# A change to a kernel

A Trainium2 kernel in raw Bass. Each change is traced through the code before it is run; then its result is given, and at the end why.

## The inputs

From the reference program:

~~~python
kernel_name = 'mk_dlrm_tower_d1_rec_r8_e531a7'
~~~

The reference program's inputs, by name, type and shape:

~~~text
dense_ctx: float32 [512, 16]
ids: int32 [512, 39]
tbl_0: float32 [1250, 16]
tbl_1: float32 [12500, 16]
tbl_2: float32 [1250, 16]
tbl_3: float32 [1000, 16]
tbl_4: float32 [125000, 16]
tbl_5: float32 [1000, 16]
tbl_6: float32 [12500, 16]
tbl_7: float32 [12500, 16]
tbl_8: float32 [1000, 16]
tbl_9: float32 [1250, 16]
tbl_10: float32 [12500, 16]
tbl_11: float32 [1250, 16]
tbl_12: float32 [1000, 16]
tbl_13: float32 [1250, 16]
tbl_14: float32 [1000, 16]
tbl_15: float32 [1000, 16]
tbl_16: float32 [12500, 16]
tbl_17: float32 [1250, 16]
tbl_18: float32 [12500, 16]
tbl_19: float32 [1250, 16]
tbl_20: float32 [125000, 16]
tbl_21: float32 [1000, 16]
tbl_22: float32 [1000, 16]
tbl_23: float32 [12500, 16]
tbl_24: float32 [1000, 16]
tbl_25: float32 [1250, 16]
tbl_26: float32 [1250, 16]
tbl_27: float32 [1250, 16]
tbl_28: float32 [12500, 16]
tbl_29: float32 [12500, 16]
tbl_30: float32 [12500, 16]
tbl_31: float32 [125000, 16]
tbl_32: float32 [12500, 16]
tbl_33: float32 [12500, 16]
tbl_34: float32 [12500, 16]
tbl_35: float32 [125000, 16]
tbl_36: float32 [1000, 16]
tbl_37: float32 [125000, 16]
tbl_38: float32 [12500, 16]
W_top1: float32 [400, 512]
b_top1: float32 [512]
W_top2: float32 [512, 256]
b_top2: float32 [256]
W_top3: float32 [256, 1]
L0_rec_f0: float32 [1521, 128]
L0_rec_f1: float32 [4992, 128]
L0_rec_f2: float32 [4992, 128]
~~~

## The kernel

This version passes the check below.

~~~python
from contextlib import ExitStack
import numpy as np
import concourse.bass as bass
from concourse import mybir
F32 = mybir.dt.float32
F32R = mybir.dt.float32r
I32 = mybir.dt.int32
ALU = mybir.AluOpType
ACT = mybir.ActivationFunctionType
AX_X = mybir.AxisListType.X
B = 512
F = 39
D = 16
M = 128
P = 128
FEATURES = 3 * M + 16
H1, H2 = 512, 256
COLS = 512
BLK = 8
GROUPS = B // P
TPG = 4
TILES = GROUPS * TPG
NBLK = COLS // P
LO = 64
FS = F + 1
SPT = B // TILES
SMALL = 34
ROWS = 1
CHUNKS = 12500
QUADS = ((0, 1, 2, 3), (5, 6, 7, 8), (9, 10, 11, 12), (13, 14, 15, 16), (17, 18, 19, 36),
         (21, 22, 23, 24), (25, 26, 27, 28), (29, 30, 38), (32, 33, 34))
SINGLES = (4, 20, 31, 35, 37)
TURNED = 20
GATHER_AHEAD = 14
FG = 10
ROT = 4
SPLIT = 4
C0 = 7
TURNS = F // 2 + 1
SEL_REP = 0
SEL_A = FG
SEL_B = FG + 1
NSEL = FG + 1 + C0
SEL_COLS = NSEL * P + FS
Z_RING = 4
FPB = 4
BANKS = 10
SLOTS = NBLK * BANKS
BLOCKS = TILES * NBLK
RING = 4
BY_ACT = (0, 3, 6)
FOLD_AT = 8
THIRD_AT = 2
X2_AT = 4
B_STEP = 4
FIRST_B_AT = 4
HIGH_LAG = 2
LOW_LAG = 3
CONTRACT_LAG = 8
X1_AT = 34
FIRST_X1_AT = 37
S_LAG = 18
LAST_BLOCKS = (TILES * SLOTS - 2 - S_LAG) // BANKS + 1
ROWS_AT = 33
THREE_AT = 38
FIRST_THREE_AT = 2
DIAG_AT = (1, 2, 4, 5, 7, 8, 10, 11)
L3_AT = 10
L3_SLOTS = 122
H1_AT = 137
H2_AT = 143
Y_AT = 149
W1_CUTS = (0, 8, 16, 24, 32, F)
FIRST_CUTS = 3
def runs(fields):
    found = []
    for i, f in enumerate(fields):
        if found and found[-1][1] + found[-1][2] == f:
            found[-1][2] += 1
        else:
            found.append([i, f, 1])
    return [(i, f, n, (f, F + f) if f < TURNED else (f,)) for i, f, n in found]
STORES = sum(len(at) for q in QUADS for _, _, _, at in runs(q)) + sum(2 if f < TURNED else 1 for f in SINGLES)
def fields_of(j):
    return range(FPB * j, min(FPB * j + FPB, F))
def by_act(n):
    return n % BANKS in BY_ACT
def act_banks(n):
    return n // BANKS * len(BY_ACT) + sum(1 for j in BY_ACT if j <= n % BANKS)
def dve_terms(n):
    per_block = sum(len(fields_of(j)) for j in range(BANKS) if j not in BY_ACT)
    return n // BANKS * per_block + sum(len(fields_of(j)) for j in range(n % BANKS + 1) if j not in BY_ACT)
def turns(c):
    return min(3, TURNS - 3 * c)
def depth(c):
    return F * turns(c)
def chunk_at(u, s, lag):
    c = s - lag - (FIRST_B_AT if u == 1 else 0)
    return c // B_STEP if u < TILES and c >= 0 and c % B_STEP == 0 and c // B_STEP < C0 else None
def x1_at(u):
    return FIRST_X1_AT if u == 1 else X1_AT
def low_by_dve(n):
    return n in (0, 1, 3, 5)
def lows(n, dve):
    return sum(1 for m in range(n + 1) if low_by_dve(m) == dve)
def s_block_at(t, s):
    k = t * SLOTS + s - S_LAG
    return k // BANKS if k >= 0 and k % BANKS == 0 else None
def small_fields(tables):
    return [f for f in range(F) if tables[f].shape[0] <= CHUNKS * ROWS]
def gathers_of(u):
    g, q = u // TPG + 1, u % TPG
    cuts = (0, 0, 0, 3, len(SINGLES))
    singles = [(True, g, i) for i in range(cuts[q], cuts[q + 1])] if g < GROUPS else []
    return singles + [(False, u, i) for i in range(len(QUADS))]
def gathers_at(t, s):
    found = []
    for u in range(max(2, t + 1), min(t + 4, TILES)):
        first = max(0, (u - 2) * SLOTS - GATHER_AHEAD)
        last = (u - 1) * SLOTS - GATHER_AHEAD
        x = t * SLOTS + s - first
        if 0 <= x < last - first:
            items = gathers_of(u)
            found += items[len(items) * x // (last - first):len(items) * (x + 1) // (last - first)]
    return found
def cross_network(nc, ids, ids_small, row_numbers, small_tables, tables, w0a, w0b, w1, w1_w, w2, wt1, bt1, wt2, bt2, wt3, dense_t, selectors, identity, mask8, out):
    with ExitStack() as ctx:
        def sb(name, shape, dt=F32):
            return ctx.enter_context(nc.sbuf_tensor(name, shape, dt))
        def ps(name, shape):
            return ctx.enter_context(nc.psum_tensor(name, shape, F32))
        def sem(name):
            return ctx.enter_context(nc.semaphore(name))
        w1_hi = sb("w1_hi", [P, F, M], F32R)
        w1_lo = sb("w1_lo", [P, F, M], F32R)
        w0_hi = sb("w0_hi", [P, C0, M], F32R)
        w0_lo = sb("w0_lo", [P, C0, M], F32R)
        w2_sb = sb("w2_sb", [P, F, M])
        wt1_sb = sb("wt1_sb", [P, 4, H1])
        wt2_sb = sb("wt2_sb", [P, H1 // P, H2])
        wt3_sb = sb("wt3_sb", [P, H2 // P])
        bt1_sb = sb("bt1_sb", [P, H1 // P])
        bt2_sb = sb("bt2_sb", [P, H2 // P])
        ident = sb("ident", [P, P])
        mask_sb = sb("mask_sb", [P, BLK])
        ids_sb = sb("ids_sb", [P, GROUPS, F], I32)
        ids_four = sb("ids_four", [P, TILES, F], I32)
        quad_rows = sb("quad_rows", [P, TILES, len(QUADS)], I32)
        emb_quads = sb("emb_quads", [P, 2, len(QUADS), D])
        emb_singles = sb("emb_singles", [P, 2, len(SINGLES), D])
        x0_three = sb("x0_three", [P, 2, COLS])
        x0_rows = sb("x0_rows", [P, 2, NBLK, FS])
        z = sb("z", [P, C0, COLS])
        z_parts = sb("z_parts", [P, 2, Z_RING, COLS], F32R)
        z_hi, z_lo = z_parts[:, 0], z_parts[:, 1]
        x1_parts = sb("x1_parts", [P, 2, 2, COLS], F32R)
        x1_hi, x1_lo = x1_parts[:, 0], x1_parts[:, 1]
        scaled = sb("scaled", [P, 2, len(BY_ACT), FPB * M])
        sum4 = sb("sum4", [P, FPB * M])
        x2_sb = sb("x2_sb", [P, 2, M])
        diag = sb("diag", [P, 2, NBLK, BLK, FS])
        s_sb = sb("s_sb", [P, 2, FS, P])
        r1_sb = sb("r1_sb", [P, 2, P])
        r2_sb = sb("r2_sb", [P, P])
        r3_sb = sb("r3_sb", [P, P])
        dense_sb = sb("dense_sb", [16, B])
        h1_sb = sb("h1_sb", [P, H1 // P, P])
        h2_sb = sb("h2_sb", [P, H2 // P, P])
        y_sb = sb("y_sb", [1, B])
        w1_raw = s_sb[:, 0, 0:F, :]
        w0a_raw = s_sb[:, 1, 0:C0, :]
        w0b_raw = s_sb[:, 1, C0:2 * C0, :]
        w0_raw = s_sb[:, 1, 2 * C0:3 * C0, :]
        x0_dram = nc.dram_tensor("x0_turned", [TILES, F + TURNED, COLS], F32).ap()
        y2 = [ps(f"y2_{i}", [P, COLS]) for i in range(RING)]
        acc0 = ps("acc0", [P, COLS])
        side = ps("side", [P, COLS])
        late = ps("late", [P, COLS])
        three_ps = ps("three_ps", [P, COLS])
        ids_in = sem("ids_in")
        four_ids_in = sem("four_ids_in")
        rest_ids_in = sem("rest_ids_in")
        quads_first = sem("quads_first")
        quads_rest = sem("quads_rest")
        weights_in = sem("weights_in")
        w1_in = sem("w1_in")
        top_in = sem("top_in")
        w2_in = sem("w2_in")
        blank = sem("blank")
        mask_in = sem("mask_in")
        no_diag = sem("no_diag")
        w0_sum = sem("w0_sum")
        w0_hi_in = sem("w0_hi_in")
        w0_lo_in = sem("w0_lo_in")
        w1_hi_in = sem("w1_hi_in")
        w1_lo_in = sem("w1_lo_in")
        singles_in = [sem(f"singles_in_{i}") for i in range(GROUPS)]
        quad_in = [[sem(f"quad_in_{i}_{j}") for j in range(2)] for i in range(len(QUADS))]
        stored = [sem(f"stored_{i}") for i in range(2)]
        three_in = [sem(f"three_in_{i}") for i in range(2)]
        three_up = sem("three_up")
        a_in = [sem(f"a_in_{i}") for i in range(C0)]
        rows_t = sem("rows_t")
        rows_in = sem("rows_in")
        prod = sem("prod")
        z_hi_in = sem("z_hi_in")
        z_lo_in = sem("z_lo_in")
        z_lo_dve = sem("z_lo_dve")
        z_done = sem("z_done")
        x1_hi_in = sem("x1_hi_in")
        x1_lo_in = sem("x1_lo_in")
        r1_in = sem("r1_in")
        y_ready = sem("y_ready")
        terms_in = sem("terms_in")
        y_act = sem("y_act")
        four_in = sem("four_in")
        x2_in = sem("x2_in")
        diag_in = sem("diag_in")
        s_ready = sem("s_ready")
        s_in = sem("s_in")
        r3_ready = sem("r3_ready")
        r3_in = sem("r3_in")
        h1_ready = sem("h1_ready")
        h1_in = sem("h1_in")
        h2_ready = sem("h2_ready")
        h2_in = sem("h2_in")
        o_ready = sem("o_ready")
        o_in = sem("o_in")
        y_out = sem("y_out")
        small = small_fields(tables)
        packed = small_tables.rearrange("r s c d -> (r s c) d")
        def rounds(c, u):
            return 16 * turns(c) * (u + 1)
        def turned_rows(queue, u, c):
            for r in range(turns(c)):
                shift = 3 * c + r
                queue.dma_start(z[F * r:F * r + F, c, :], x0_dram[u, shift:shift + F, :]).then_inc(a_in[c], 16)
        def load_filter(queue, a):
            for j in range(4):
                r, n = (a - j) % 4, (F - j + 3) // 4
                queue.dma_start(w1_raw[32 * a:32 * a + 32, j:F:4, :],
                                w1[32 * j:32 * j + 32, r:SPLIT * (n - 1) + r + 1:SPLIT, :]).then_inc(w1_in, 16)
        block = ctx.enter_context(nc.Block())
        @block.sync
        def _(sp):
            def store_singles(u):
                g, q = u // TPG, u % TPG
                sp.wait_ge(singles_in[g], 16 * len(SINGLES))
                for i, f in enumerate(SINGLES):
                    for at in (f, F + f)[:2 if f < TURNED else 1]:
                        sp.dma_start(x0_dram[u, at, :].rearrange("(b d) -> b d", d=D),
                                     emb_singles[SPT * q:SPT * (q + 1), g % 2, i, :]).then_inc(stored[u % 2], 16)
            def store_quad(u, i):
                sp.wait_ge(quad_in[i][u % 2], 16 * (u // 2 + 1))
                for j, f, n, rows in runs(QUADS[i]):
                    for at in rows:
                        sp.dma_start(x0_dram[u, at:at + n, :].rearrange("f (b d) -> (f b) d", d=D),
                                     emb_quads[SPT * j:SPT * (j + n), u % 2, i, :]).then_inc(stored[u % 2], 16)
            def three(u):
                if u >= 2:
                    sp.wait_ge(three_up, u - 1)
                    sp.wait_ge(rows_t, u - 1)
                for r in range(3):
                    sp.dma_start(x0_three[F * r:F * r + F, u % 2, :], x0_dram[u, 0:F, :]).then_inc(three_in[u % 2], 16)
            sp.dma_start(ids_sb[:, 0, :], ids[0:P, :]).then_inc(ids_in, 16)
            for j in range(4):
                sp.dma_start(ids_four[32 * j:32 * j + 32, 0, :], ids[0:SPT, :]).then_inc(four_ids_in, 16)
            sp.dma_start(ident[:, :], identity[:, 0:P]).then_inc(weights_in, 16)
            load_filter(sp, 0)
            sp.dma_start(ids_sb[:, 1:GROUPS, :], ids[P:B, :].rearrange("(g p) f -> p g f", p=P)).then_inc(rest_ids_in, 16)
            for j in range(4):
                sp.dma_start(ids_four[32 * j:32 * j + 32, 1:TILES, :],
                             ids[SPT:B, :].rearrange("(t p) f -> p t f", p=SPT)).then_inc(rest_ids_in, 16)
            sp.dma_start(w0a_raw, w0a).then_inc(weights_in, 16)
            sp.dma_start(w0b_raw, w0b).then_inc(weights_in, 16)
            for u in range(TILES):
                store_singles(u)
                for i in range(len(QUADS)):
                    store_quad(u, i)
                sp.wait_ge(stored[u % 2], 16 * STORES * (u // 2 + 1))
                three(u)
                for c in range(C0):
                    if u == 0 and c % 2 == 0:
                        continue
                    if u > 0:
                        n = C0 * (u - 1) + c
                        if low_by_dve(n):
                            sp.wait_ge(z_lo_dve, lows(n, True))
                        else:
                            sp.wait_ge(z_lo_in, lows(n, False))
                    turned_rows(sp, u, c)
                if u == 1:
                    sp.dma_start(w2_sb[:, :, :], w2).then_inc(w2_in, 16)
                    sp.dma_start(wt1_sb[:, 0:3, :], wt1[0:3 * P, :].rearrange("(c p) n -> p c n", p=P)).then_inc(top_in, 16)
                    sp.dma_start(wt1_sb[0:16, 3, :], wt1[3 * P:FEATURES, :]).then_inc(top_in, 16)
                    sp.dma_start(wt2_sb[:, :, :], wt2.rearrange("(c p) n -> p c n", p=P)).then_inc(top_in, 16)
                    sp.dma_start(wt3_sb[:, :], wt3).then_inc(top_in, 16)
                    sp.dma_start(bt1_sb[:, :], bt1).then_inc(top_in, 16)
                    sp.dma_start(bt2_sb[:, :], bt2).then_inc(top_in, 16)
                    sp.dma_start(dense_sb[:, :], dense_t).then_inc(top_in, 16)
            sp.wait_ge(o_in, GROUPS)
            sp.dma_start(out.rearrange("b o -> o b"), y_sb[:, :]).then_inc(y_out, 16)
            sp.wait_ge(y_out, 16)
        @block.gpsimd
        def _(pool):
            def single(g, i):
                f = SINGLES[i]
                if g >= 2 and i == 0:
                    pool.wait_ge(stored[0], 16 * STORES * (2 * (g - 1)))
                    pool.wait_ge(stored[1], 16 * STORES * (2 * (g - 1)))
                pool.indirect_dma_start(
                    out=emb_singles[:, g % 2, i, :], out_offset=None, in_=tables[f][:, :],
                    in_offset=bass.IndirectOffsetOnAxis(ap=ids_sb[:, g, f:f + 1], axis=0),
                ).then_inc(singles_in[g], 16)
            def quad(u, i):
                n = len(QUADS[i])
                if u >= 2 and i == 0:
                    pool.wait_ge(stored[u % 2], 16 * STORES * (u // 2))
                pool.indirect_dma_start(
                    out=emb_quads[0:SPT * n, u % 2, i, :], out_offset=None, in_=packed,
                    in_offset=bass.IndirectOffsetOnAxis(ap=quad_rows[0:SPT * n, u, i:i + 1], axis=0),
                ).then_inc(quad_in[i][u % 2], 16)
            def low_part(u, c):
                n = C0 * u + c
                pool.wait_ge(z_hi_in, n + 1)
                if n >= Z_RING:
                    pool.wait_ge(z_done, n - Z_RING + 1)
                k = depth(c)
                pool.tensor_tensor(z_lo[0:k, n % Z_RING, :], z[0:k, c, :], z_hi[0:k, n % Z_RING, :].bitcast(F32),
                                   ALU.subtract).then_inc(z_lo_in, 1)
            def fold_two(k):
                pool.wait_ge(terms_in, dve_terms(BANKS * k + BY_ACT[2] - 1))
                if k > 0:
                    pool.wait_ge(x2_in, k)
                pool.tensor_tensor(sum4[:, :], scaled[:, k % 2, 0, :], scaled[:, k % 2, 1, :],
                                   ALU.add).then_inc(four_in, 1)
            def fold_three(k):
                pool.wait_ge(terms_in, dve_terms(BANKS * k + BANKS - 1))
                pool.wait_ge(four_in, 2 * k + 1)
                pool.tensor_tensor(sum4[:, :], sum4[:, :], scaled[:, k % 2, 2, :], ALU.add).then_inc(four_in, 1)
            pool.wait_ge(ids_in, 16)
            for i in range(len(SINGLES)):
                single(0, i)
            pool.wait_ge(quads_first, 1)
            for i in range(len(QUADS)):
                quad(0, i)
            pool.wait_ge(rest_ids_in, 80)
            pool.wait_ge(quads_rest, 1)
            for i in range(4):
                quad(1, i)
            low_part(0, 2)
            quad(1, 4)
            low_part(0, 4)
            quad(1, 5)
            low_part(0, 6)
            for i in range(6, len(QUADS)):
                quad(1, i)
            for t in range(TILES):
                for s in range(SLOTS):
                    k, j = NBLK * t + s // BANKS, s % BANKS
                    c = chunk_at(t + 1, s, LOW_LAG)
                    if c is not None:
                        low_part(t + 1, c)
                    if j == FOLD_AT:
                        fold_two(k)
                    if j == THIRD_AT and k > 0:
                        fold_three(k - 1)
                    for alone, a, i in gathers_at(t, s):
                        if alone:
                            single(a, i)
                        else:
                            quad(a, i)
            fold_three(BLOCKS - 1)
        @block.scalar
        def _(act):
            def copy(dst, src):
                return act.activation(dst, src, ACT.Copy)
            def rows(u):
                act.wait_ge(rows_t, u + 1)
                if u >= 2:
                    act.wait_ge(terms_in, dve_terms(SLOTS * (u - 1) - 1))
                copy(x0_rows[:, u % 2, :, 0:F],
                     side[:, 0:NBLK * F].rearrange("p (k f) -> p k f", f=F)).then_inc(rows_in, 1)
            def spread_rows(t, b):
                at = slice(32 * (b // 2), 32 * (b // 2) + 32)
                if b == 0:
                    act.wait_ge(rows_in, t + 1)
                    if t >= 2:
                        act.wait_ge(s_ready, NBLK * (t - 1))
                act.activation(diag[at, t % 2, :, b, :], x0_rows[at, t % 2, :, :], ACT.Copy,
                               scale=mask_sb[at, b:b + 1]).then_inc(diag_in, 1)
            def three(u):
                act.wait_ge(three_in[u % 2], 48 * (u // 2 + 1))
                if u > 0:
                    act.wait_ge(prod, C0 * u)
                copy(three_ps[0:3 * F, :], x0_three[0:3 * F, u % 2, :]).then_inc(three_up, 1)
            def high_part(u, c):
                n = C0 * u + c
                act.wait_ge(prod, n + 1)
                if n >= Z_RING:
                    act.wait_ge(z_done, n - Z_RING + 1)
                k = depth(c)
                copy(z_hi[0:k, n % Z_RING, :], z[0:k, c, :]).then_inc(z_hi_in, 1)
            def x1_high(u):
                act.wait_ge(z_done, C0 * u + C0)
                if u >= 2:
                    act.wait_ge(y_ready, SLOTS * (u - 1))
                copy(x1_hi[:, u % 2, :], acc0[:, :]).then_inc(x1_hi_in, 1)
            def scale_bank(n):
                k, j = n // BANKS, n % BANKS
                t = k // NBLK
                act.wait_ge(y_ready, n + 1)
                if j == BY_ACT[0] and k >= 2:
                    act.wait_ge(four_in, 2 * (k - 1))
                for i, f in enumerate(fields_of(j)):
                    done = act.activation(scaled[:, k % 2, BY_ACT.index(j), i * M:(i + 1) * M],
                                          y2[n % RING][:, i * M:(i + 1) * M], ACT.Copy,
                                          scale=x0_rows[:, t % 2, k % NBLK, f:f + 1])
                done.then_inc(y_act, 1)
            def s_out(k):
                act.wait_ge(s_ready, k + 1)
                g, at = k // (TPG * NBLK), BLK * (k % (TPG * NBLK))
                if at == 0 and g >= 2:
                    act.wait_ge(r3_ready, g - 1)
                copy(s_sb[:, g % 2, :, at:at + BLK],
                     side[:, 0:BLK * FS].rearrange("p (b f) -> p f b", f=FS)).then_inc(s_in, 1)
            def r2_out(g):
                act.wait_ge(s_in, (g + 1) * TPG * NBLK)
                if g > 0:
                    act.wait_ge(h1_ready, g)
                copy(r2_sb[:, :], s_sb[:, g % 2, F, :])
            def r3_out(g):
                act.wait_ge(r3_ready, g + 1)
                copy(r3_sb[:, :], late[:, 0:P]).then_inc(r3_in, 1)
            def h1_out(g):
                act.wait_ge(h1_ready, g + 1)
                for c in range(H1 // P):
                    done = act.activation(h1_sb[:, c, :], late[:, c * P:(c + 1) * P], ACT.Relu, bias=bt1_sb[:, c:c + 1])
                done.then_inc(h1_in, 1)
            def h2_out(g):
                act.wait_ge(h2_ready, g + 1)
                for c in range(H2 // P):
                    done = act.activation(h2_sb[:, c, :], late[:, c * P:(c + 1) * P], ACT.Relu, bias=bt2_sb[:, c:c + 1])
                done.then_inc(h2_in, 1)
            def y_out_of(g):
                act.wait_ge(o_ready, g + 1)
                copy(y_sb[:, g * P:(g + 1) * P], late[0:1, 0:P]).then_inc(o_in, 1)
            act.wait_ge(four_ids_in, 64)
            for a in range(1, 4):
                load_filter(act, a)
            act.wait_ge(w1_in, 256)
            for a, b in zip(W1_CUTS, W1_CUTS[1:]):
                cut = slice(a, b)
                copy(w1_hi[:, cut, :], w1_raw[:, cut, :]).then_inc(w1_hi_in, 1)
            act.wait_ge(w0_sum, 1)
            copy(w0_hi[:, :, :], w0_raw).then_inc(w0_hi_in, 1)
            act.wait_ge(stored[0], 16 * STORES)
            for c in range(0, C0, 2):
                turned_rows(act, 0, c)
            three(0)
            for c in range(C0):
                high_part(0, c)
                if c == 4:
                    rows(0)
            x1_high(0)
            act.wait_ge(mask_in, 1)
            act.wait_ge(blank, 1)
            act.wait_ge(no_diag, 1)
            for t in range(TILES):
                g, q = t // TPG, t % TPG
                for s in range(SLOTS):
                    n = t * SLOTS + s
                    if by_act(n):
                        scale_bank(n)
                    c = chunk_at(t + 1, s, HIGH_LAG)
                    if c is not None:
                        high_part(t + 1, c)
                    if t + 1 < TILES and s == x1_at(t + 1):
                        x1_high(t + 1)
                    k = s_block_at(t, s - 1)
                    if k is not None:
                        s_out(k)
                        if k % (TPG * NBLK) == TPG * NBLK - 1:
                            r2_out(k // (TPG * NBLK))
                    if t + 1 < TILES and s == ROWS_AT + 1:
                        rows(t + 1)
                    if s in DIAG_AT:
                        spread_rows(t, DIAG_AT.index(s))
                    if t == 0 and s == FIRST_THREE_AT:
                        three(1)
                    if t + 2 < TILES and s == THREE_AT:
                        three(t + 2)
                    if g > 0:
                        x = q * SLOTS + s
                        if x == L3_AT + L3_SLOTS:
                            r3_out(g - 1)
                        if x == H1_AT + 4:
                            h1_out(g - 1)
                        if x == H2_AT + 2:
                            h2_out(g - 1)
                        if x == Y_AT + 1:
                            y_out_of(g - 1)
            for k in range(LAST_BLOCKS, BLOCKS):
                s_out(k)
            r2_out(GROUPS - 1)
            r3_out(GROUPS - 1)
            h1_out(GROUPS - 1)
            h2_out(GROUPS - 1)
            y_out_of(GROUPS - 1)
        @block.vector
        def _(dve):
            def quad_numbers(tiles):
                for i, fields in enumerate(QUADS):
                    for j, f in enumerate(fields):
                        at = slice(SPT * j, SPT * j + SPT)
                        done = dve.tensor_scalar(quad_rows[at, tiles, i], ids_four[at, tiles, f],
                                                 small.index(f) * CHUNKS * ROWS, None, ALU.add)
                return done
            def low_part(c):
                dve.wait_ge(z_hi_in, c + 1)
                if c >= Z_RING:
                    dve.wait_ge(z_done, c - Z_RING + 1)
                k = depth(c)
                dve.tensor_tensor(z_lo[0:k, c % Z_RING, :], z[0:k, c, :], z_hi[0:k, c % Z_RING, :].bitcast(F32),
                                  ALU.subtract).then_inc(z_lo_dve, 1)
            def product(u, c):
                if c == 0:
                    dve.wait_ge(three_up, u + 1)
                dve.wait_ge(a_in[c], rounds(c, u))
                k = depth(c)
                dve.tensor_tensor(z[0:k, c, :], z[0:k, c, :], three_ps[0:k, :], ALU.mult).then_inc(prod, 1)
            def x1_low(u):
                dve.wait_ge(x1_hi_in, u + 1)
                if u >= 2:
                    dve.wait_ge(y_ready, SLOTS * (u - 1))
                dve.tensor_tensor(x1_lo[:, u % 2, :], acc0[:, :], x1_hi[:, u % 2, :].bitcast(F32),
                                  ALU.subtract).then_inc(x1_lo_in, 1)
            def sum_x1(u):
                if u >= 2 * TPG and u % TPG == 0:
                    dve.wait_ge(h1_ready, u // TPG - 1)
                at = SPT * (u % TPG)
                dve.tensor_reduce(r1_sb[:, u // TPG % 2, at:at + SPT],
                                  acc0[:, :].rearrange("p (b d) -> p b d", d=D), AX_X, ALU.add).then_inc(r1_in, 1)
            def add_bank(n):
                k, j = n // BANKS, n % BANKS
                t = k // NBLK
                dve.wait_ge(y_ready, n + 1)
                first = dve_terms(n) - len(fields_of(j))
                h = sum(1 for a in BY_ACT if a < j) - 1
                if j == BY_ACT[h] + 1:
                    dve.wait_ge(y_act, act_banks(n - 1))
                for i, f in enumerate(fields_of(j)):
                    x0_f = x0_rows[:, t % 2, k % NBLK, f:f + 1]
                    part = scaled[:, k % 2, h, i * M:(i + 1) * M]
                    if j > BY_ACT[h] + 1:
                        dve.wait_ge(terms_in, first + i - FPB + 1)
                    dve.scalar_tensor_tensor(part, y2[n % RING][:, i * M:(i + 1) * M], x0_f, part,
                                             ALU.mult, ALU.add).then_inc(terms_in, 1)
            def x2_of(k):
                dve.wait_ge(four_in, 2 * k + 2)
                if k >= 2:
                    dve.wait_ge(s_ready, k - 1)
                dve.tensor_reduce(x2_sb[:, k % 2, :], sum4[:, :].rearrange("p (f m) -> p m f", f=FPB),
                                  AX_X, ALU.add).then_inc(x2_in, 1)
            def second_filter_low(i):
                cut = slice(W1_CUTS[i], W1_CUTS[i + 1])
                dve.wait_ge(w1_hi_in, i + 1)
                dve.tensor_tensor(w1_lo[:, cut, :], w1_raw[:, cut, :], w1_hi[:, cut, :].bitcast(F32),
                                  ALU.subtract).then_inc(w1_lo_in, 1)
            dve.memset(x0_rows[:, :, :, F:FS], 1.0).then_inc(blank, 1)
            dve.memset(diag[:, :, :, :, :], 0.0).then_inc(no_diag, 1)
            dve.wait_ge(four_ids_in, 64)
            quad_numbers(slice(0, 1)).then_inc(quads_first, 1)
            dve.wait_ge(rest_ids_in, 80)
            quad_numbers(slice(1, TILES)).then_inc(quads_rest, 1)
            dve.wait_ge(weights_in, 48)
            dve.tensor_reduce(mask_sb[:, :], ident[:, :].rearrange("p (b d) -> p b d", d=D),
                              AX_X, ALU.add).then_inc(mask_in, 1)
            dve.tensor_tensor(w0_raw, w0a_raw, w0b_raw, ALU.add).then_inc(w0_sum, 1)
            dve.wait_ge(w0_hi_in, 1)
            dve.tensor_tensor(w0_lo[:, :, :], w0_raw, w0_hi[:, :, :].bitcast(F32), ALU.subtract).then_inc(w0_lo_in, 1)
            dve.wait_ge(quad_in[len(QUADS) - 1][0], 16)
            for i in range(FIRST_CUTS):
                second_filter_low(i)
            for c in range(C0):
                product(0, c)
                if c > 0 and low_by_dve(c - 1):
                    low_part(c - 1)
            x1_low(0)
            sum_x1(0)
            for i in range(FIRST_CUTS, len(W1_CUTS) - 1):
                second_filter_low(i)
            for t in range(TILES):
                for s in range(SLOTS):
                    n = t * SLOTS + s
                    if not by_act(n):
                        add_bank(n)
                    c = chunk_at(t + 1, s, 0)
                    if c is not None:
                        product(t + 1, c)
                    if t + 1 < TILES and s == x1_at(t + 1) + 1:
                        x1_low(t + 1)
                    if t + 1 < TILES and s == x1_at(t + 1) + 2:
                        sum_x1(t + 1)
                    if s % BANKS == X2_AT and n > BANKS:
                        x2_of(n // BANKS - 1)
            x2_of(BLOCKS - 1)
        @block.tensor
        def _(pe):
            def rows_of(u):
                pe.wait_ge(three_in[u % 2], 48 * (u // 2 + 1))
                for k in range(NBLK):
                    mm = pe.matmul(side[:, k * F:(k + 1) * F], x0_three[0:F, u % 2, k * P:(k + 1) * P],
                                   ident[0:F, 0:F], start=True, stop=True)
                mm.then_inc(rows_t, 1)
            def contract(u, c):
                n = C0 * u + c
                s, k = n % Z_RING, depth(c)
                if c == 0 and u > 0:
                    pe.wait_ge(r1_in, u)
                pe.wait_ge(z_hi_in, n + 1)
                pe.matmul(acc0[:, :], w0_hi[0:k, c, :], z_hi[0:k, s, :], start=c == 0, stop=False)
                pe.matmul(acc0[:, :], w0_lo[0:k, c, :], z_hi[0:k, s, :], start=False, stop=False)
                if low_by_dve(n):
                    pe.wait_ge(z_lo_dve, lows(n, True))
                else:
                    pe.wait_ge(z_lo_in, lows(n, False))
                pe.matmul(acc0[:, :], w0_hi[0:k, c, :], z_lo[0:k, s, :], start=False, stop=c == C0 - 1).then_inc(z_done, 1)
            def layer2(n):
                k, j = n // BANKS, n % BANKS
                t = k // NBLK
                if n >= RING and by_act(n - RING):
                    pe.wait_ge(y_act, act_banks(n - RING))
                elif n >= RING:
                    pe.wait_ge(terms_in, dve_terms(n - RING))
                if n % SLOTS == 0:
                    pe.wait_ge(x1_hi_in, t + 1)
                    pe.wait_ge(x1_lo_in, t + 1)
                f = fields_of(j)
                if n < BANKS:
                    pe.wait_ge(w1_lo_in, sum(1 for at in W1_CUTS[:-1] if at <= f[-1]))
                cols = slice(k % NBLK * P, k % NBLK * P + P)
                dst = y2[n % RING][:, 0:len(f) * M]
                hi = w1_hi[:, f[0]:f[-1] + 1, :].rearrange("p f m -> p (f m)")
                lo = w1_lo[:, f[0]:f[-1] + 1, :].rearrange("p f m -> p (f m)")
                pe.matmul(dst, x1_hi[:, t % 2, cols], hi, start=True, stop=False)
                pe.matmul(dst, x1_hi[:, t % 2, cols], lo, start=False, stop=False)
                pe.matmul(dst, x1_lo[:, t % 2, cols], hi, start=False, stop=True).then_inc(y_ready, 1)
            def s_block(k):
                pe.wait_ge(x2_in, k + 1)
                pe.wait_ge(diag_in, BLK * (k // NBLK + 1))
                pe.matmul(side[:, 0:BLK * FS], x2_sb[:, k % 2, :],
                          diag[:, k // NBLK % 2, k % NBLK, :, :].rearrange("p b f -> p (b f)"),
                          start=True, stop=True).then_inc(s_ready, 1)
            def layer3(g, fields):
                if 0 in fields:
                    pe.wait_ge(s_in, (g + 1) * TPG * NBLK)
                    pe.wait_ge(w2_in, 16)
                    if g > 0:
                        pe.wait_ge(o_in, g)
                for f in fields:
                    mm = pe.matmul(late[:, 0:P], w2_sb[:, f, :], s_sb[:, g % 2, f, :], start=f == 0, stop=f == F - 1)
                    if f == F - 1:
                        mm.then_inc(r3_ready, 1)
            def top1(g, c):
                if c == 0:
                    pe.wait_ge(r3_in, g + 1)
                    pe.wait_ge(r1_in, TPG * (g + 1))
                    pe.wait_ge(top_in, 112)
                cut = slice(c * P, (c + 1) * P)
                for i, x in enumerate((r1_sb[:, g % 2, :], r2_sb[:, :], r3_sb[:, :])):
                    pe.matmul(late[:, cut], wt1_sb[:, i, cut], x, start=i == 0, stop=False)
                mm = pe.matmul(late[:, cut], wt1_sb[0:16, 3, cut], dense_sb[:, g * P:(g + 1) * P], start=False, stop=True)
                if c == H1 // P - 1:
                    mm.then_inc(h1_ready, 1)
            def top2(g, c):
                if c == 0:
                    pe.wait_ge(h1_in, g + 1)
                cut = slice(c * P, (c + 1) * P)
                for i in range(H1 // P):
                    mm = pe.matmul(late[:, cut], wt2_sb[:, i, cut], h1_sb[:, i, :], start=i == 0, stop=i == 3)
                if c == H2 // P - 1:
                    mm.then_inc(h2_ready, 1)
            def top3(g):
                pe.wait_ge(h2_in, g + 1)
                for i in range(H2 // P):
                    mm = pe.matmul(late[0:1, 0:P], wt3_sb[:, i:i + 1], h2_sb[:, i, :], start=i == 0, stop=i == 1)
                mm.then_inc(o_ready, 1)
            def keep_warm(n):
                for _ in range(n):
                    pe.matmul(late[:, :], w0_hi[:, 0, :], w0_hi[:, 0:4, :].rearrange("p c m -> p (c m)"),
                              start=True, stop=True)
            pe.wait_ge(w0_hi_in, 1)
            pe.wait_ge(w0_lo_in, 1)
            pe.wait_ge(weights_in, 48)
            pe.wait_ge(quad_in[6][0], 16)
            keep_warm(30)
            for c in range(C0):
                contract(0, c)
                if c == 4:
                    rows_of(0)
                elif c < C0 - 1:
                    keep_warm(2)
            pe.wait_ge(rows_in, 1)
            pe.wait_ge(w1_hi_in, len(W1_CUTS) - 1)
            for t in range(TILES):
                g, q = t // TPG, t % TPG
                for s in range(SLOTS):
                    layer2(t * SLOTS + s)
                    c = chunk_at(t + 1, s, CONTRACT_LAG)
                    if c is not None:
                        contract(t + 1, c)
                    if t + 1 < TILES and s == ROWS_AT:
                        if t > 0:
                            pe.wait_ge(s_in, NBLK * t + 2)
                        else:
                            pe.wait_ge(s_in, 2)
                        rows_of(t + 1)
                    k = s_block_at(t, s)
                    if k is not None:
                        if t + 1 < TILES and s == S_LAG + 2 * BANKS:
                            pe.wait_ge(rows_in, t + 2)
                        elif k > 0:
                            pe.wait_ge(s_in, k)
                        s_block(k)
                    if g > 0:
                        x = q * SLOTS + s
                        at = x - L3_AT
                        if 0 <= at < L3_SLOTS:
                            fields = range(F * at // L3_SLOTS, F * (at + 1) // L3_SLOTS)
                            if len(fields):
                                layer3(g - 1, fields)
                        if 0 <= x - H1_AT < 4:
                            top1(g - 1, x - H1_AT)
                        if 0 <= x - H2_AT < 2:
                            top2(g - 1, x - H2_AT)
                        if x == Y_AT:
                            top3(g - 1)
            g = GROUPS - 1
            for k in range(LAST_BLOCKS, BLOCKS):
                pe.wait_ge(s_in, k)
                s_block(k)
            layer3(g, range(F))
            for c in range(4):
                top1(g, c)
            for c in range(2):
                top2(g, c)
            top3(g)
def selector_matrices():
    s = np.zeros((F + 1, SEL_COLS), np.float32)
    for g in range(FG):
        for j in range(4):
            if 4 * g + j < F:
                s[4 * g + j, (SEL_REP + g) * P + 32 * j:(SEL_REP + g) * P + 32 * j + 32] = 1.0
    for r in range(3):
        for f in range(F):
            s[f, SEL_A * P + F * r + f] = 1.0
    for c in range(C0):
        for r in range(3):
            if 3 * c + r <= F // 2:
                for f in range(F):
                    s[(f + 3 * c + r) % F, (SEL_B + c) * P + F * r + f] = 1.0
    for f in range(FS):
        s[f, NSEL * P + f] = 1.0
    full = np.zeros((P, SEL_COLS), np.float32)
    full[0:F + 1] = s
    full[LO:LO + F] = s[0:F]
    return full
def kernel(**inputs):
    import concourse.bacc as bacc
    from concourse.bass_utils import run_bass_kernel_spmd
    f0 = np.asarray(inputs["L0_rec_f0"]).reshape(F, F, M)
    f1 = np.asarray(inputs["L0_rec_f1"]).reshape(F, M, M)
    f2 = np.asarray(inputs["L0_rec_f2"]).reshape(F, M, M)
    w0a = np.zeros((P, C0, M), np.float32)
    w0b = np.zeros((P, C0, M), np.float32)
    for c in range(C0):
        for r in range(3):
            shift = 3 * c + r
            if shift <= F // 2:
                f = np.arange(F)
                w0a[F * r:F * r + F, c] = f0[f, (f + shift) % F]
                if shift:
                    w0b[F * r:F * r + F, c] = f0[(f + shift) % F, f]
    w1 = np.zeros((P, FG * SPLIT, M), np.float32)
    w1_w = np.zeros((P, FG, M), np.float32)
    for g in range(FG):
        for j in range(4):
            if 4 * g + j < F:
                for r in range(ROT):
                    at = 32 * ((j + r) % 4)
                    dst = w1[:, SPLIT * g + r] if r < SPLIT else w1_w[:, g]
                    dst[32 * j:32 * j + 32] = f1[4 * g + j, at:at + 32]
    position = np.arange(P)
    tables = [np.asarray(inputs[f"tbl_{f}"]) for f in range(F)]
    small = small_fields(tables)
    small_tables = np.zeros((ROWS, SMALL, CHUNKS, D), np.float32)
    for i, f in enumerate(small):
        small_tables[:, i, 0:tables[f].shape[0] // ROWS] = tables[f].reshape(-1, ROWS, D).transpose(1, 0, 2)
    ids_small = np.ascontiguousarray(np.asarray(inputs["ids"]).T[small, 0:P])
    row_numbers = (np.arange(CHUNKS)[None, :] * ROWS + np.arange(ROWS)[:, None]).astype(np.float32)
    mask8 = (position[:, None] % BLK == np.arange(BLK)[None, :]).astype(np.float32)
    arrays = {
        "ids": np.asarray(inputs["ids"]),
        "ids_small": ids_small, "row_numbers": row_numbers, "small_tables": small_tables,
        **{f"tbl_{f}": np.asarray(inputs[f"tbl_{f}"]) for f in range(F)},
        "w0a": w0a, "w0b": w0b, "w1": w1, "w1_w": w1_w,
        "w2": np.ascontiguousarray(f2.transpose(1, 0, 2)),
        "W_top1": np.asarray(inputs["W_top1"]),
        "b_top1": np.ascontiguousarray(np.asarray(inputs["b_top1"]).reshape(H1 // P, P).T),
        "W_top2": np.asarray(inputs["W_top2"]),
        "b_top2": np.ascontiguousarray(np.asarray(inputs["b_top2"]).reshape(H2 // P, P).T),
        "W_top3": np.ascontiguousarray(np.asarray(inputs["W_top3"]).reshape(H2 // P, P).T),
        "dense_t": np.ascontiguousarray(np.asarray(inputs["dense_ctx"]).T),
        "selectors": selector_matrices(),
        "identity": np.tile(np.eye(P, dtype=np.float32), (1, 2)),
        "mask8": mask8,
    }
    nc = bacc.Bacc("TRN2", target_bir_lowering=False, num_devices=1)
    ap = {name: nc.dram_tensor(f"in_{name}_dram", a.shape, mybir.dt.from_np(a.dtype), kind="ExternalInput").ap()
          for name, a in arrays.items()}
    y = nc.dram_tensor("out_0_dram", (B, 1), F32, kind="ExternalOutput").ap()
    cross_network(nc, ap["ids"], ap["ids_small"], ap["row_numbers"], ap["small_tables"], [ap[f"tbl_{f}"] for f in range(F)], ap["w0a"], ap["w0b"], ap["w1"], ap["w1_w"], ap["w2"],
                  ap["W_top1"], ap["b_top1"], ap["W_top2"], ap["b_top2"], ap["W_top3"], ap["dense_t"],
                  ap["selectors"], ap["identity"], ap["mask8"], y)
    r = run_bass_kernel_spmd(nc, [{f"in_{name}_dram": a for name, a in arrays.items()}], core_ids=[0])
    return r.results[0]["out_0_dram"]
~~~

## The check

Each version is built for the chip and then run in the instruction-level simulator with its race detector on. The run must end, and the outputs must be finite and agree with the reference within bounds. A version can fail by a data race, a semaphore race, a deadlock, NaN or inf, wrong values, a read of memory that it has not written, or a refusal by the build. The simulator fills memory that was never written with NaN and refuses most reads of bytes that still belong to an earlier tile.

## Change 1, to the kernel above

~~~diff
--- before.py
+++ after.py
@@ -17,6 +17,7 @@
 H1, H2 = 512, 256
 COLS = 512
 BLK = 8
+HALF = BLK // 2
 GROUPS = B // P
 TPG = 4
 TILES = GROUPS * TPG
@@ -51,15 +52,15 @@
 BY_ACT = (0, 3, 6)
 FOLD_AT = 8
 THIRD_AT = 2
-X2_AT = 4
+X2_AT = 5
 B_STEP = 4
 FIRST_B_AT = 4
 HIGH_LAG = 2
 LOW_LAG = 3
-CONTRACT_LAG = 8
-X1_AT = 34
-FIRST_X1_AT = 37
-S_LAG = 18
+CONTRACT_LAG = 9
+X1_AT = 35
+FIRST_X1_AT = 38
+S_LAG = 17
 LAST_BLOCKS = (TILES * SLOTS - 2 - S_LAG) // BANKS + 1
 ROWS_AT = 33
 THREE_AT = 38
@@ -106,6 +107,11 @@
 def s_block_at(t, s):
     k = t * SLOTS + s - S_LAG
     return k // BANKS if k >= 0 and k % BANKS == 0 else None
+def second_half(k):
+    t, s = divmod(k * BANKS + S_LAG, SLOTS)
+    if t == 0 or t == TILES:
+        return None
+    return "acc0" if s < BANKS else "three_ps" if s > 2 * BANKS else None
 def small_fields(tables):
     return [f for f in range(F) if tables[f].shape[0] <= CHUNKS * ROWS]
 def gathers_of(u):
@@ -157,6 +163,7 @@
         x1_hi, x1_lo = x1_parts[:, 0], x1_parts[:, 1]
         scaled = sb("scaled", [P, 2, len(BY_ACT), FPB * M])
         sum4 = sb("sum4", [P, FPB * M])
+        sum2 = sb("sum2", [P, 2 * M])
         x2_sb = sb("x2_sb", [P, 2, M])
         diag = sb("diag", [P, 2, NBLK, BLK, FS])
         s_sb = sb("s_sb", [P, 2, FS, P])
@@ -214,6 +221,7 @@
         terms_in = sem("terms_in")
         y_act = sem("y_act")
         four_in = sem("four_in")
+        two_in = sem("two_in")
         x2_in = sem("x2_in")
         diag_in = sem("diag_in")
         s_ready = sem("s_ready")
@@ -338,6 +346,8 @@
                 pool.wait_ge(terms_in, dve_terms(BANKS * k + BANKS - 1))
                 pool.wait_ge(four_in, 2 * k + 1)
                 pool.tensor_tensor(sum4[:, :], sum4[:, :], scaled[:, k % 2, 2, :], ALU.add).then_inc(four_in, 1)
+                pool.wait_ge(four_in, 2 * k + 2)
+                pool.tensor_tensor(sum2[:, :], sum4[:, 0:2 * M], sum4[:, 2 * M:4 * M], ALU.add).then_inc(two_in, 1)
             pool.wait_ge(ids_in, 16)
             for i in range(len(SINGLES)):
                 single(0, i)
@@ -370,7 +380,6 @@
                             single(a, i)
                         else:
                             quad(a, i)
-            fold_three(BLOCKS - 1)
         @block.scalar
         def _(act):
             def copy(dst, src):
@@ -422,8 +431,15 @@
                 g, at = k // (TPG * NBLK), BLK * (k % (TPG * NBLK))
                 if at == 0 and g >= 2:
                     act.wait_ge(r3_ready, g - 1)
-                copy(s_sb[:, g % 2, :, at:at + BLK],
-                     side[:, 0:BLK * FS].rearrange("p (b f) -> p f b", f=FS)).then_inc(s_in, 1)
+                if second_half(k) is None:
+                    copy(s_sb[:, g % 2, :, at:at + BLK],
+                         side[:, 0:BLK * FS].rearrange("p (b f) -> p f b", f=FS)).then_inc(s_in, 1)
+                else:
+                    copy(s_sb[:, g % 2, :, at:at + HALF],
+                         side[:, 0:HALF * FS].rearrange("p (b f) -> p f b", f=FS))
+                    src = {"acc0": acc0, "three_ps": three_ps}[second_half(k)]
+                    copy(s_sb[:, g % 2, :, at + HALF:at + BLK],
+                         src[:, 0:HALF * FS].rearrange("p (b f) -> p f b", f=FS)).then_inc(s_in, 1)
             def r2_out(g):
                 act.wait_ge(s_in, (g + 1) * TPG * NBLK)
                 if g > 0:
@@ -557,11 +573,17 @@
                     dve.scalar_tensor_tensor(part, y2[n % RING][:, i * M:(i + 1) * M], x0_f, part,
                                              ALU.mult, ALU.add).then_inc(terms_in, 1)
             def x2_of(k):
-                dve.wait_ge(four_in, 2 * k + 2)
+                dve.wait_ge(two_in, k + 1)
                 if k >= 2:
                     dve.wait_ge(s_ready, k - 1)
-                dve.tensor_reduce(x2_sb[:, k % 2, :], sum4[:, :].rearrange("p (f m) -> p m f", f=FPB),
-                                  AX_X, ALU.add).then_inc(x2_in, 1)
+                dve.tensor_tensor(x2_sb[:, k % 2, :], sum2[:, 0:M], sum2[:, M:2 * M], ALU.add).then_inc(x2_in, 1)
+            def last_x2(k):
+                dve.wait_ge(terms_in, dve_terms(BANKS * k + BANKS - 1))
+                dve.wait_ge(four_in, 2 * k + 1)
+                dve.tensor_tensor(sum4[:, :], sum4[:, :], scaled[:, k % 2, 2, :], ALU.add).then_inc(four_in, 1)
+                dve.wait_ge(four_in, 2 * k + 2)
+                dve.tensor_tensor(sum2[:, :], sum4[:, 0:2 * M], sum4[:, 2 * M:4 * M], ALU.add).then_inc(two_in, 1)
+                x2_of(k)
             def second_filter_low(i):
                 cut = slice(W1_CUTS[i], W1_CUTS[i + 1])
                 dve.wait_ge(w1_hi_in, i + 1)
@@ -604,20 +626,21 @@
                         sum_x1(t + 1)
                     if s % BANKS == X2_AT and n > BANKS:
                         x2_of(n // BANKS - 1)
-            x2_of(BLOCKS - 1)
+            last_x2(BLOCKS - 1)
         @block.tensor
         def _(pe):
             def rows_of(u):
                 pe.wait_ge(three_in[u % 2], 48 * (u // 2 + 1))
                 for k in range(NBLK):
-                    mm = pe.matmul(side[:, k * F:(k + 1) * F], x0_three[0:F, u % 2, k * P:(k + 1) * P],
-                                   ident[0:F, 0:F], start=True, stop=True)
+                    mm = pe.transpose(side[:, k * F:(k + 1) * F], x0_three[0:F, u % 2, k * P:(k + 1) * P], ident[0:F, 0:F])
                 mm.then_inc(rows_t, 1)
             def contract(u, c):
                 n = C0 * u + c
                 s, k = n % Z_RING, depth(c)
                 if c == 0 and u > 0:
                     pe.wait_ge(r1_in, u)
+                if c == 0 and u > 1:
+                    pe.wait_ge(s_in, NBLK * (u - 1))
                 pe.wait_ge(z_hi_in, n + 1)
                 pe.matmul(acc0[:, :], w0_hi[0:k, c, :], z_hi[0:k, s, :], start=c == 0, stop=False)
                 pe.matmul(acc0[:, :], w0_lo[0:k, c, :], z_hi[0:k, s, :], start=False, stop=False)
@@ -649,9 +672,19 @@
             def s_block(k):
                 pe.wait_ge(x2_in, k + 1)
                 pe.wait_ge(diag_in, BLK * (k // NBLK + 1))
-                pe.matmul(side[:, 0:BLK * FS], x2_sb[:, k % 2, :],
-                          diag[:, k // NBLK % 2, k % NBLK, :, :].rearrange("p b f -> p (b f)"),
-                          start=True, stop=True).then_inc(s_ready, 1)
+                spread = diag[:, k // NBLK % 2, k % NBLK, :, :].rearrange("p b f -> p (b f)")
+                half = HALF * FS
+                if second_half(k) is None:
+                    pe.matmul(side[:, 0:BLK * FS], x2_sb[:, k % 2, :], spread, start=True, stop=True).then_inc(s_ready, 1)
+                else:
+                    if second_half(k) == "three_ps":
+                        pe.wait_ge(prod, C0 * min((k * BANKS + S_LAG) // SLOTS + 2, TILES))
+                    else:
+                        pe.wait_ge(r1_in, (k * BANKS + S_LAG) // SLOTS + 1)
+                    to = {"acc0": acc0, "three_ps": three_ps}[second_half(k)]
+                    pe.matmul(side[:, 0:half], x2_sb[0:P // 2, k % 2, :], spread[0:P // 2, 0:half], start=True, stop=True)
+                    pe.matmul(to[:, 0:half], x2_sb[P // 2:P, k % 2, :], spread[P // 2:P, half:2 * half],
+                              start=True, stop=True).then_inc(s_ready, 1)
             def layer3(g, fields):
                 if 0 in fields:
                     pe.wait_ge(s_in, (g + 1) * TPG * NBLK)
~~~

### Trace

1. Hunks in order.
   - `HALF = 4` is added.
   - `X2_AT` goes 4→5, `CONTRACT_LAG` 8→9, `X1_AT` 34→35, `FIRST_X1_AT` 37→38 and `S_LAG` 18→17.
   - `second_half(k)` is new and picks `acc0` or `three_ps`.
   - `sum2` (SBUF, 1024 B per partition) and semaphore `two_in` are new.
   - Pool `fold_three` gains an add into `sum2`, and the final `fold_three(BLOCKS - 1)` leaves Pool.
   - ACT `s_out` may read two banks.
   - DVE `x2_of` reads `sum2`, and `last_x2` is new.
   - PE: `rows_of` uses `transpose`, `contract` waits on `s_in`, and `s_block` may split into two matmuls with waits on `prod` or `r1_in`.

2. Space. The big terms are w1 39936, w0 7168, w2 19968, wt1 and wt2 12288, z and z_parts 30720, x1 8192, scaled 12288, diag 10240 and s_sb 40960. With the rest the total before is about 205488 B. With `sum2` it is 206512 B, against about 212992 B usable, so it fits.

3. `second_half(k)` by hand, with SLOTS = NBLK * BANKS = 4 * 10 = 40.
   - k=0,1,2 give t=0: None.
   - k=3 gives 47 → t=1, s=7: `acc0`.
   - k=4 gives s=17: None. k=5 gives s=27 and k=6 gives s=37: `three_ps`.
   - k=62 gives t=15, s=37: `three_ps`. k=63 gives t=16: None.

4. Is the split of the contraction exact? `mask_sb` is the identity summed over groups of 16 columns, so mask[p, b] is 1 only for p//16 == b. Samples 0..3 live in partitions 0..63 and samples 4..7 in 64..127. Columns 0:160 against `x2_sb[0:64]` and 160:320 against `x2_sb[64:128]` drop only zeros. The two row tiles write different banks (`side` and `to`). The Trainium skill's page on TensorE has matmuls complete in program order, so the single `s_ready` increment on the second covers the first.

5. The `sum2` chain. `fold_three(k)` writes `sum4`, waits `four_in` 2k+2, writes `sum2` and increments `two_in`. `x2_of(k)` waits `two_in` k+1. Could `sum2` or `sum4` be overwritten early? `fold_two(k+1)` waits `x2_in` k+1 before it, and `x2_in` k+1 follows the read of `sum2`. That closes it. The old reduction over f and the new pairwise adds sum the same four terms.

6. `last_x2(63)`: Pool has done `fold_two(63)` (`four_in` 127 = 2*63+1), and DVE waits exactly that, adds the third part to reach 128, then `two_in` 64. The counts agree, with no second `fold_three(63)`.

7. `side` around `rows_of`. With S_LAG 17 the blocks in a tile fall at s=7 (k=4t-1), 17 (4t), 27 (4t+1) and 37 (4t+2). `rows_of(t+1)` at s=33 waits `s_in` 4t+2, which is block 4t+1 copied at s=28. At s=37, `S_LAG + 2 * BANKS` matches and `rows_in` t+2 is awaited; `s_in` 4t+2 = k was already met at s=33. This is ordered.

8. `three_ps`. At s=27 and 37 of tile t, PE waits `prod` 7*min(t+2, 16), meaning all products of tile t+1 (the last at s=24). ACT's `s_out` at s=38 stands in its loop ahead of `three(t+2)` at the same s, so the bank is read before it is refilled. PE's reuse waits `s_in` k. No gap shows here.

9. `acc0`, middle trip t=2. The block at s=7 is k=7. `contract(3, 0)` comes at s=9 and waits `s_in` NBLK*2 = 8, so block 7 has been copied. Before writing, block 7 waits `r1_in` (70+17)//40+1 = 3, which needs `sum_x1` of 0, 1 and 2. The question is whether each `sum_x1` is issued.

10. Issue points of `sum_x1` on DVE. `sum_x1(0)` runs before the loop, so `r1_in` = 1. In the loop the condition is `s == x1_at(t + 1) + 2`. For t≥1, x1_at = 35 and s = 37, inside range(40). For t=0, `x1_at(1)` returns `FIRST_X1_AT` = 38:
    - `x1_high(1)` on ACT at s=38 runs.
    - `x1_low(1)` on DVE at s=39 runs.
    - `sum_x1(1)` needs s == 40, while `for s in range(SLOTS)` ends at 39.

    It is never emitted. With the old 37 it fell at 39, the last slot. Nothing else increments `r1_in`: its only `then_inc` is in `sum_x1`.

11. Consequence. Tile 0 finishes: `contract(1, 6)` is at s = 9+4+24 = 37, `x1_hi_in` and `x1_lo_in` reach 2, and PE's `layer2(40)` starts. In tile 1 at s=7, PE reaches `s_block(3)`, whose `second_half` is `acc0`, and executes `pe.wait_ge(r1_in, (k * BANKS + S_LAG) // SLOTS + 1)` = 47//40+1 = 2. `r1_in` stands at 1.

12. Can DVE supply the missing count later? Its next increment is `sum_x1(2)` at tile 1, s=37. To get there it must pass `add_bank(48)` at s=8, which waits `y_ready` 49. PE issued `layer2(47)` before the block, so `y_ready` stops at 48. DVE cannot pass, and PE waits on DVE. ACT stops in `s_out(3)` at s=8 on `s_ready` 4, and Pool stops on its folds. SP waits for `o_in` at the end. The cycle is closed on every schedule. Even without the new wait, `contract(2, 0)` at s=9 awaits `r1_in` 2 and would stop likewise.

13. Does anything fail earlier? In tile 0 the blocks 0..2 use the single matmul form. `x2_of(0)` is at n=15 after `fold_three(0)` at n=12, and `s_block(0)` is at 17. `pe.transpose` takes in [39,128], identity [39,39] and an fp32 output [128,39], all consistent. Operands start at partitions 0 and 64, which are legal row tiles. No race or unwritten read appears up to tile 1, slot 7.

14. Weighing. The one certain fault is the lost `sum_x1(1)`, pushed past the last slot by `FIRST_X1_AT = 38`. PE then waits for `r1_in` 2 forever in tile 1. The forecast is a deadlock.

Verdict before the run: it deadlocks (chance of passing: 2 in 100).

### Result

The version deadlocked.

~~~text
DeadlockException: Deadlock detected!
simulate(): machine quiescent with 28 timeline(s) still parked — deadlock:
  core 0 I-1299: parked on SemWait { wait: SyncWait { sync_type: semaphore, id: 154, ant_name: Some("z_hi_in"), wait_mode: sem_ge_imm, wait_value: Some(17), wait_reg: None }, receive_overhead_ns: 8 }
  core 0 I-2641: parked on SemWait { wait: SyncWait { sync_type: semaphore, id: 168, ant_name: Some("s_ready"), wait_mode: sem_ge_imm, wait_value: Some(4), wait_reg: None }, receive_overhead_ns: 8 }
  core 0 I-270: parked on SemWait { wait: SyncWait { sync_type: semaphore, id: 130, ant_name: Some("quad_in_4_1"), wait_mode: sem_ge_imm, wait_value: Some(32), wait_reg: None }, receive_overhead_ns: 0 }
  core 0 I-4760: parked on SemWait { wait: SyncWait { sync_type: semaphore, id: 161, ant_name: Some("y_ready"), wait_mode: sem_ge_imm, wait_value: Some(49), wait_reg: None }, receive_overhead_ns: 11 }
  core 0 I-8638: parked on SemWait { wait: SyncWait { sync_type: semaphore, id: 160, ant_name: Some("r1_in"), wait_mode: sem_ge_imm, wait_value: Some(2), wait_reg: None }, receive_overhead_ns: 29 }
[cut]
~~~

## Trying a fix

Step 10 found this fault. In the message, the tensor engine waits for `r1_in` 2, vector for `y_ready` 49 and scalar for `s_ready` 4. Pool waits for `z_hi_in` 17, not in a fold. `FIRST_X1_AT` must leave slot 39 for `sum_x1(1)`, so only that line returns to 37.

~~~diff
--- before.py
+++ after.py
@@ -60,5 +60,5 @@
 CONTRACT_LAG = 9
 X1_AT = 35
-FIRST_X1_AT = 38
+FIRST_X1_AT = 37
 S_LAG = 17
 LAST_BLOCKS = (TILES * SLOTS - 2 - S_LAG) // BANKS + 1
~~~

With 37, `x1_low(1)` falls in slot 38 and `sum_x1(1)` in slot 39, so `r1_in` reaches 2. The new risk is `x1_high(1)` sharing slot 37 with `contract(1, 6)`; its wait for `z_done` 14 orders the two, and that contraction needs only earlier scalar and Pool work. No space changes. Behind the deadlock lie the first split blocks in `acc0` and `three_ps`, whose waits on `r1_in`, `prod` and `s_in` appear closed. A pass is likely. Chance of passing: 90 in 100.

The patched version failed with a data race.

~~~text
RaceCondition: Single-core race (core 0)
WRITE(three_ps) without proper synchronization with prior op READ(three_ps) which is Activation instruction #181, but this WRITE is only synchronized with Activation instructions through #174.
Prior Instruction I-2722 : ACT Activation out=[dt.float32@s_sb_set+52:[[10240, 128], [128, 40], [1, 4]]] in=[dt.float32@three_ps_set:[[512, 128], [1, 40], [40, 4]], 0, 1, 0] func=ActivationFunctionType.Copy  update:S[s_in]++1
Current Instruction I-2725 : ACT Activation wait:S[prod]>=21 out=[dt.float32@three_ps_set:[[512, 117], [1, 512]]] in=[dt.float32@x0_three_set+512:[[1024, 117], [1, 512]], 0, 1, 0] func=ActivationFunctionType.Copy  update:S[three_up]++1
~~~

### A second try, on top of the first

The deadlock is gone; a race it hid now shows. I-2722 is the second copy of `s_out(6)`, reading `three_ps` and incrementing `s_in`. I-2725 is `three(3)`, overwriting that bank behind `prod` 21 alone. Both run on scalar in tile 1, slot 38. The split put a reader there that `prod` does not cover, since those products are finished before block 6 is written. Step 8 relied on program order; the message reports synchronization only through #174, short of #181. A repair must make `three(u)` wait for block `NBLK * (u - 2) + 2`, hence `s_in` at `NBLK * (u - 1) - 1`: 7 for `u` = 3. Blocks 0 to 2 are not split, so `u` starts at 3. Waiting inside `three` covers every refill; tensor reuse already waits for `s_in`.

~~~diff
--- before.py
+++ after.py
@@ -403,4 +403,6 @@
                 if u > 0:
                     act.wait_ge(prod, C0 * u)
+                if u > 2:
+                    act.wait_ge(s_in, NBLK * (u - 1) - 1)
                 copy(three_ps[0:3 * F, :], x0_three[0:3 * F, u % 2, :]).then_inc(three_up, 1)
             def high_part(u, c):
~~~

The count is the one that `s_out` of the preceding block raises in the same slot, so the wait covers both split reads of the tile and cannot wait for an event still to be issued by scalar. Later `s_in` increments follow the wait in order. Refills of `sum4`, `sum2`, `acc0` and `side` appear covered by `x2_in`, `four_in`, `s_in` and `rows_in`. What remains is a fault in later tiles or `last_x2` that the run has not reached. Chance of passing: 88 in 100.

The patched version passed the check.

The patched version passed the check; it was not run on a chip. The second run confirms that the line back at 37 removes the deadlock, and the last that the added wait orders the refill after the read. The first try's "appear closed" is false for `three_ps`: its refill lacked a wait on `s_in`. The second try's "behind `prod` 21 alone" leaves out that `three(3)` also waits for `three_in[1]` 96, which counts loads of `x0_three` and no read of `three_ps`. The two patches together cure both faults. They give up scalar's freedom to start the refill before its own copy completes, and the later `FIRST_X1_AT`.

## Why change 1 failed

The deadlock follows a rule of the code: a wait needs its increments to be emitted. With `FIRST_X1_AT` at 37, `sum_x1(1)` fell in the last slot of tile 0.

A chip would hang too, since the instruction is absent from the program; not run. The Trainium skill's page on debugging hangs names unsatisfiable semaphore waits as a cause.

The second rule comes from the race message: on the scalar engine, an earlier place does not by itself order one compute instruction's read before another's overwrite. Before the change the DVE products were the only readers of `three_ps`, and their count covered the refill.

The trace in hindsight. The forecast was right about the deadlock. Step 10 decided it, with steps 11 and 12 giving three of the waits in the message.

Step 12 is false in "Pool stops on its folds". In Pool's `low_part` the wait is n+1, so the parked count belongs to n=16, which is `low_part(2, 2)` at tile 1, s = 3+8 = 11. The preceding fold, `fold_two(4)` at s=8, needs `dve_terms(45)` and `x2_in` 4, both of which DVE had supplied by s=5.

Step 12 is also false in "SP waits for `o_in` at the end". The message shows a wait on `quad_in_4_1` 32, which is `store_quad(3, 4)` on SP. Pool issues that gather, `quad(3, 4)`, in slot 11 of tile 1, after the `low_part(2, 2)` on which it is parked.

Step 8 is false in "No gap shows here". It took ACT program order as enough between the copy out of `three_ps` and its refill, and the second run reported that pair as a race. The patched version passed with an `s_in` wait there. Step 14 counted one certain fault; the deadlock hid this second one.

To carry over. When a constant that places work in an unrolled loop is raised, check every offset added to it against the loop's range, since a condition past the last trip silently drops the instruction and its increment. When a buffer gains a reader, check that a wait or an explicit drain before its next overwrite orders it after that reader, even on the same engine.
